# A change to a kernel

A Trainium2 kernel in Tile. Each change is traced through the code before it is run; then its result is given, and at the end why.

## The inputs

From the reference program:

~~~python
kernel_name = 'mk_gnn_ffn_d4_gnn_r8_5af5a5'
~~~

The reference program's inputs, by name, type and shape:

~~~text
x: float32 [1250, 512]
src: int32 [20000]
dst: int32 [20000]
edge_attr_4: float32 [20000, 4]
L0_gnn_W: float32 [512, 512]
L0_gnn_b: float32 [512]
L0_ffn_gate_w: float32 [8, 512]
L0_ffn_gate_b: float32 [8]
L0_ffn_w1: float32 [8, 512, 2048]
L0_ffn_b1: float32 [8, 2048]
L0_ffn_w2: float32 [8, 2048, 512]
L0_ffn_b2: float32 [8, 512]
L1_gnn_W: float32 [512, 512]
L1_gnn_W_edge: float32 [4, 512]
L1_gnn_att_src: float32 [4, 128]
L1_gnn_att_dst: float32 [4, 128]
L1_gnn_att_edge: float32 [4, 128]
L1_gnn_bias: float32 [512]
L1_gnn_gamma: float32 [512]
L1_gnn_beta: float32 [512]
L1_ffn_Wr: float32 [512, 8]
L1_ffn_br: float32 [8]
L1_ffn_W1: float32 [8, 512, 256]
L1_ffn_b1: float32 [8, 256]
L1_ffn_W2: float32 [8, 256, 512]
L1_ffn_b2: float32 [8, 512]
L2_gnn_W1: float32 [512, 1024]
L2_gnn_att_src1: float32 [4, 256]
L2_gnn_att_dst1: float32 [4, 256]
L2_gnn_b1: float32 [1024]
L2_gnn_W2: float32 [1024, 1024]
L2_gnn_att_src2: float32 [4, 256]
L2_gnn_att_dst2: float32 [4, 256]
L2_gnn_b2: float32 [1024]
L2_gnn_fcW: float32 [1024, 512]
L2_gnn_fcb: float32 [512]
L2_ffn_gfc1_w: float32 [512, 512]
L2_ffn_gfc1_b: float32 [512]
L2_ffn_gfc2_w: float32 [8, 512]
L2_ffn_gfc2_b: float32 [8]
L2_ffn_W1: float32 [256, 512]
L2_ffn_b1: float32 [256]
L2_ffn_W2: float32 [512, 256]
L2_ffn_b2: float32 [512]
L2_ffn_ln_g: float32 [512]
L2_ffn_ln_b: float32 [512]
L2_ffn_tv_W1: float32 [8, 256, 512]
L2_ffn_tv_b1: float32 [8, 256]
L2_ffn_tv_W2: float32 [8, 512, 256]
L2_ffn_tv_b2: float32 [8, 512]
L2_ffn_tv_ln_g: float32 [8, 512]
L2_ffn_tv_ln_b: float32 [8, 512]
L3_gnn_W_self: float32 [512, 512]
L3_gnn_W_neigh: float32 [512, 512]
L3_gnn_bias: float32 [512]
L3_gnn_gamma: float32 [512]
L3_gnn_beta: float32 [512]
L3_ffn_W_router: float32 [512, 32]
L3_ffn_b_router: float32 [32]
L3_ffn_W_up: float32 [8, 512, 1365]
L3_ffn_b_up: float32 [8, 1365]
L3_ffn_W_down: float32 [32, 1365, 512]
L3_ffn_b_down: float32 [32, 512]
~~~

## The kernel

This version passes the check below. Parts that the changes do not touch are left out, as marked.

~~~python
from contextlib import ExitStack
import concourse.bass as bass
import concourse.tile as tile
from concourse import mybir
from concourse._compat import with_exitstack
from concourse.masks import make_identity
F32 = mybir.dt.float32
F16 = mybir.dt.float16
BF16 = mybir.dt.bfloat16
I32 = mybir.dt.int32
U32 = mybir.dt.uint32
U16 = mybir.dt.uint16
AF = mybir.ActivationFunctionType
OP = mybir.AluOpType
AX = mybir.AxisListType
ds = bass.ds
N = 1250
E = 20000
D = 512
P = 125
NT = N // P
# ... lines 22 to 29 left out
class Net:
    def __init__(self, ctx, tc, a):
        self.ctx, self.tc, self.nc, self.a = ctx, tc, tc.nc, a
        nc = self.nc
        self.psum = ctx.enter_context(tc.tile_pool(name="psum", bufs=8, space=bass.MemoryType.PSUM))
        self.wst = ctx.enter_context(tc.tile_pool(name="wst", bufs=4))
# ... lines 36 to 39 left out
        self.iota = c.tile([128, N], F16, name="iota")
        nc.gpsimd.iota(self.iota, pattern=[[1, N]], base=0, channel_multiplier=0,
# ... lines 42 to 47 left out
        self.X = c.tile([P, NT, D], F32, name="X")
        self.CT = c.tile([P, NT, N], U16, name="CT")
# ... lines 50 to 52 left out
        self.wa = [c.tile([128, kt, 8], F32, name=f"wa{j}") for j, kt in ((1, 4), (2, 8))]
        self.mbd = tc.dram_tile([N, N], BF16, name="mbd")
    def pool(self, ctx, name, bufs=1):
        return ctx.enter_context(self.tc.tile_pool(name=name, bufs=bufs))
    def bank(self, name):
        return self.psum.tile([128, 512], F32, name=name, tag="b")
    def weights(self, src, p, n, name):
        w = self.wst.tile([128, 2048], F32, name=name, tag="w")
        dst = w[:p, :n]
        if len(src.shape) == 3:
            dst = dst.rearrange("p (k n) -> p k n", k=src.shape[1])
        self.nc.sync.dma_start(dst, src)
        return dst
# ... lines 66 to 69 left out
    def copy(self, out, in_):
        self.flip ^= 1
        if self.flip:
            self.nc.scalar.copy(out, in_)
        else:
            self.nc.vector.tensor_copy(out, in_)
    def rsqrt(self, pool, out, v, name):
# ... lines 77 to 80 left out
        nc.vector.reciprocal(out, s)
# ... lines 82 to 85 left out
    def layernorm(self, pool, out, x, name):
# ... lines 87 to 94 left out
        r = pool.tile([P, NT], F32, name=name + "_r")
# ... lines 96 to 99 left out
        for i in range(NT):
            if i % 2:
                nc.scalar.activation(out[:, i, :], x[:, i, :], AF.Identity,
                                     bias=nmr[:, i:i + 1], scale=r[:, i:i + 1])
# ... lines 104 to 106 left out
    def transposed(self, out, x, k0=0, kn=4):
        for c0, cn in CHUNKS:
            for k in range(kn):
                ps = self.bank("xt_ps")
                for i in range(cn // P):
                    self.nc.tensor.transpose(ps[:, i * P:(i + 1) * P],
                                             x[:, c0 // P + i, k * 128:(k + 1) * 128], self.ident[:P, :P])
                self.copy(out[:, k0 + k, c0:c0 + cn], ps[:, :cn])
    def normed(self, ctx, name, transposed=True):
        pool = self.pool(ctx, name)
        XN = pool.tile([P, NT, D], F32, name=name + "_xn")
        self.layernorm(pool, XN, self.X, name)
        XNT = None
        if transposed:
            XNT = pool.tile([128, 4, N], F32, name=name + "_xnt")
            self.transposed(XNT, XN)
        return XN, XNT
    def prelude(self):
        nc, tc, a = self.nc, self.tc, self.a
        X, ES, SI = self.X, self.ES, self.SI
        with ExitStack() as ctx:
# ... lines 128 to 134 left out
            nc.gpsimd.dma_start(X, a["x"].rearrange("(t p) d -> p t d", p=P))
# ... lines 136 to 153 left out
            nc.vector.tensor_reduce(blk, ge[:, 1:NT, :].rearrange("p b j -> p j b"), AX.X, OP.add)
# ... lines 155 to 179 left out
            add = p.tile([P, NT], F32, name="add")
            nc.vector.scalar_tensor_tensor(add, start[:P, :], float(GS), ps[:P, 0:NT], OP.mult, OP.add)
            nc.vector.tensor_scalar(add, add, -1.0, None, OP.add)
            nc.vector.tensor_tensor(scan, scan, add[:, :, None].to_broadcast([P, NT, EJ]), OP.add)
            nc.vector.tensor_tensor(scan, scan, oh, OP.mult)
            pos = p.tile([P, EJ], F32, name="pos")
            nc.vector.tensor_reduce(pos, scan.rearrange("p b j -> p j b"), AX.X, OP.add)
# ... lines 187 to 211 left out
        with ExitStack() as ctx:
            p = self.pool(ctx, "cnt")
            q = self.pool(ctx, "cnt2", bufs=6)
            C = p.tile([P, NT, N], F32, name="C")
# ... lines 216 to 218 left out
            cols = [(0, 512), (512, 512), (1024, N - 1024)]
            for g in range(NG):
                b = nc.vector.value_load(self.bgrp[0:1, g:g + 1], min_val=0, max_val=NT - 1)
                pss = [self.bank(f"c_ps{i}") for i in range(3)]
                for k in range(4):
# ... lines 224 to 226 left out
                    ohs = q.tile([128, N], F16, name="ohs")
                    nc.vector.tensor_scalar(ohs, self.iota, ES[:, t, 0:1], None, OP.is_equal)
                    for i, (c0, cn) in enumerate(cols):
                        nc.tensor.matmul(pss[i][:P, :cn], lhsT=ohd, rhs=ohs[:, c0:c0 + cn],
                                         start=k == 0, stop=k == 3)
                for i, (c0, cn) in enumerate(cols):
                    dst = C[:, ds(b, 1), c0:c0 + cn]
                    nc.vector.tensor_tensor(dst, dst, pss[i][:P, None, :cn], OP.add)
            deg = p.tile([P, NT], F32, name="deg")
            nc.vector.tensor_reduce(deg, C, AX.X, OP.add)
# ... lines 237 to 239 left out
            nc.vector.reciprocal(self.rdeg, d3)
            for t in range(NT):
                mb = q.tile([P, N], BF16, name="mb")
                nc.vector.tensor_scalar(mb, C[:, t, :], 0.0, -BIG, OP.is_equal, OP.mult)
                nc.gpsimd.dma_start(self.mbd[t * P:(t + 1) * P, :], mb)
            for s in range(NT):
                for c0, cn in CHUNKS:
                    ps = self.bank("ct_ps")
                    for i in range(cn // P):
                        nc.tensor.transpose(ps[:P, i * P:(i + 1) * P],
                                            C[:, c0 // P + i, s * P:(s + 1) * P], self.ident[:P, :P])
                    self.copy(self.CT[:, s, c0:c0 + cn], ps[:P, :cn])
    def l0_gnn(self):
        nc, a, X = self.nc, self.a, self.X
        with ExitStack() as ctx:
# ... lines 255 to 257 left out
            w = self.weights(a["L0_gnn_W"].rearrange("(k p) n -> p k n", p=128), 128, 2048, "g0w")
            bb = self.rowbc(p, a["L0_gnn_b"], D, "g0b")
            H = p.tile([P, NT, D], F32, name="g0h")
            for i in range(NT):
# ... lines 262 to 265 left out
                nc.scalar.activation(H[:, i, :], ps[:P, :], AF.Copy, scale=self.dinv[:, i:i + 1])
            for i in range(NT):
                ct = self.counts(q, i, "g0ct")
                ps = self.bank("g0_ps2")
                for s in range(NT):
                    nc.tensor.matmul(ps[:P, :], lhsT=ct[:, s, :], rhs=H[:, s, :],
# ... lines 272 to 275 left out
                nc.vector.scalar_tensor_tensor(X[:, i, :], t, 0.0, X[:, i, :], OP.max, OP.add)
    def counts(self, pool, i, name):
        ct = pool.tile([P, NT, P], F32, name=name)
        self.nc.gpsimd.tensor_copy(ct, self.CT[:, :, i * P:(i + 1) * P])
        return ct
    def router(self, ctx, XNT, w, b, ne, name):
# ... lines 282 to 289 left out
        nc.vector.tensor_reduce(mx, lg, AX.X, OP.max)
        nc.vector.tensor_tensor(lg, lg, mx[:, :, None].to_broadcast([P, NT, ne]), OP.subtract)
        nc.scalar.activation(lg, lg, AF.Exp)
        nc.vector.tensor_reduce(mx, lg, AX.X, OP.add)
        nc.vector.reciprocal(mx, mx)
        nc.vector.tensor_tensor(lg, lg, mx[:, :, None].to_broadcast([P, NT, ne]), OP.mult)
        return lg
    def logits(self, out, XNT, w, bias, ne, name):
        nc = self.nc
        ps = self.bank(name + "_ps")
# ... lines 300 to 303 left out
        nc.vector.tensor_tensor(out, ps[:P, :NT * ne].rearrange("p (t e) -> p t e", t=NT),
                                bias[:P, None, :].to_broadcast([P, NT, ne]), OP.add)
    def topk(self, p, wm, ne, k, rows, name, dup=False):
# ... lines 307 to 311 left out
        with ExitStack() as c2:
            q = self.pool(c2, name + "_t")
            wt = q.tile([ne, N], F32, name=name + "_wt")
            for c0, cn in CHUNKS:
                ps = self.bank(name + "_ps")
                for i in range(cn // P):
                    nc.tensor.transpose(ps[:ne, i * P:(i + 1) * P], wm[:, c0 // P + i, :],
                                        self.ident[:P, :P])
                self.copy(wt[:, c0:c0 + cn], ps[:ne, :cn])
# ... lines 321 to 348 left out
    def l0_ffn(self):
        nc, tc, a, X = self.nc, self.tc, self.a, self.X
        ne, cap, hid = 8, 187, 2048
        rows = [(0, 128), (128, cap - 128)]
        xnd = tc.dram_tile([N, D], F32, name="f0xn")
        xd = tc.dram_tile([N, D], F32, name="f0x")
        with ExitStack() as ctx:
# ... lines 356 to 360 left out
            with ExitStack() as c2:
                XN, XNT = self.normed(c2, "f0n")
                nc.gpsimd.dma_start(xnd.rearrange("(t p) d -> p t d", p=P), XN)
                nc.gpsimd.dma_start(xd.rearrange("(t p) d -> p t d", p=P), X)
# ... lines 365 to 374 left out
                for k in range(2):
                    nc.vector.tensor_tensor(mk[:, k], i2[:, :, k:k + 1].to_broadcast([P, NT, ne]),
                                            self.iota[:P, None, :ne].to_broadcast([P, NT, ne]), OP.is_equal)
# ... lines 378 to 382 left out
            for e in range(ne):
                xgt = q.tile([128, 4, cap], F32, name="f0xgt")
                xgs = []
                for r, (r0, rn) in enumerate(rows):
                    xg = q.tile([128, D], F32, name=f"f0xg{r}")
                    self.gather(xg[:rn, :], xnd, idx[:rn, r, e:e + 1])
                    xgs.append(xg)
                for k in range(4):
                    ps = self.bank("f0_ps")
                    for r, (r0, rn) in enumerate(rows):
                        nc.tensor.transpose(ps[:, r0:r0 + rn], xgs[r][:rn, k * 128:(k + 1) * 128],
                                            self.ident[:rn, :rn])
                    self.copy(xgt[:, k, :], ps[:, :cap])
                ht = q.tile([128, hid // 128, cap], F32, name="f0ht")
                w1 = a["L0_ffn_w1"][e].rearrange("(k p) (c n) -> c p k n", p=128, c=4)
                for c in range(4):
                    w = self.weights(w1[c], 128, 2048, "f0w1")
                    for f in range(4):
# ... lines 401 to 405 left out
                        nc.scalar.activation(ht[:, ft, :], ps[:, :cap], AF.Gelu, bias=b1[:, e, ft:ft + 1])
                w2 = a["L0_ffn_w2"][e].rearrange("(c f p) n -> c p f n", p=128, c=4)
                acc = [self.bank(f"f0_ps2{r}") for r in range(2)]
                for c in range(4):
                    w = self.weights(w2[c], 128, 2048, "f0w2")
                    for f in range(4):
                        for r, (r0, rn) in enumerate(rows):
                            nc.tensor.matmul(acc[r][:rn, :], lhsT=ht[:, 4 * c + f, r0:r0 + rn],
                                             rhs=w[:, f, :], start=c == 0 and f == 0, stop=False)
                for r, (r0, rn) in enumerate(rows):
# ... lines 416 to 420 left out
            nc.gpsimd.dma_start(X, xd.rearrange("(t p) d -> p t d", p=P))
    def l1_gnn(self):
        nc, tc, a, X, ES, SI = self.nc, self.tc, self.a, self.X, self.ES, self.SI
        nh, ch = 4, 128
        tw = nh * (ch + 1) + nh
        t1 = tc.dram_tile([N, tw], F32, name="t1")
        with ExitStack() as ctx:
# ... lines 428 to 432 left out
            with ExitStack() as c2:
                _, XNT = self.normed(c2, "g1n")
                q = self.pool(c2, "g1q")
                w = self.weights(a["L1_gnn_W"].rearrange("(k p) n -> p k n", p=128), 128, 2048, "g1w")
                att = q.tile([128, 3, D], F32, name="g1att")
                for j, nm in enumerate(("L1_gnn_att_src", "L1_gnn_att_dst", "L1_gnn_att_edge")):
# ... lines 439 to 443 left out
                for k in range(4):
                    for j in range(2):
                        nc.vector.tensor_tensor(tmp, w[:, k, :], att[:, j, :], OP.mult)
                        nc.vector.tensor_reduce(wa[:, k, j * nh:(j + 1) * nh],
                                                tmp.rearrange("p (h c) -> p h c", h=nh), AX.X, OP.add)
# ... lines 449 to 453 left out
                for k in range(4):
                    nc.vector.tensor_tensor(tmp, we[:, k, :], att[:, 2, :], OP.mult)
                    nc.vector.tensor_reduce(wf[:, k, :], tmp.rearrange("p (h c) -> p h c", h=nh),
                                            AX.X, OP.add)
# ... lines 458 to 464 left out
                es = q.tile([128, 4], F32, name="g1es")
                nc.vector.tensor_reduce(es, ES[:, :, 2:6].rearrange("p t k -> p k t"), AX.X, OP.add)
                ps = self.bank("g1_ps0")
                nc.tensor.matmul(ps[:, 0:4], lhsT=self.ones, rhs=es, start=True, stop=True)
# ... lines 469 to 482 left out
                for i in range(NT):
# ... lines 484 to 487 left out
                    self.copy(ACC[:, i, :, 0:ch], ps[:P, :].rearrange("p (h c) -> p h c", h=nh))
# ... lines 489 to 492 left out
                nc.vector.tensor_tensor(M, M, al[:P].to_broadcast([P, NT, nh]), OP.add)
# ... lines 494 to 496 left out
            with ExitStack() as c2:
                q = self.pool(c2, "g1f")
                q2 = self.pool(c2, "g1f2", bufs=2)
# ... lines 500 to 504 left out
                nc.vector.reciprocal(den, den)
                O = q.tile([P, NT, D], F32, name="g1o")
                ps = self.bank("g1_ps3")
                for i in range(NT):
                    ov = O[:, i, :].rearrange("p (h c) -> p h c", h=nh)
                    nc.vector.tensor_tensor(ov, ACC[:, i, :, 0:ch],
                                            den[:, i, :, None].to_broadcast([P, nh, ch]), OP.mult)
# ... lines 512 to 515 left out
                nc.vector.tensor_scalar(mu, ps, 1.0 / N, None, OP.mult)
                ps = self.bank("g1_ps4")
                for i in range(NT):
                    nc.vector.tensor_tensor(O[:, i, :], O[:, i, :], mu[:P, :], OP.subtract)
                    sq = q2.tile([P, D], F32, name="g1sq")
# ... lines 521 to 523 left out
                nc.vector.tensor_scalar(var, ps, 1.0 / N, EPS, OP.mult, OP.add)
# ... lines 525 to 527 left out
                for i in range(NT):
                    nc.vector.tensor_tensor(O[:, i, :], O[:, i, :], rs[:P, :], OP.mult)
                    nc.vector.tensor_tensor(X[:, i, :], X[:, i, :], bet[:P, :], OP.add)
                    nc.vector.tensor_tensor(X[:, i, :], X[:, i, :], O[:, i, :], OP.add)
    def l1_ffn(self):
        nc, tc, a, X = self.nc, self.tc, self.a, self.X
# ... lines 534 to 536 left out
        with ExitStack() as ctx:
# ... lines 538 to 543 left out
            nc.sync.dma_start(xs.rearrange("(g p) d -> p g d", p=128), z[:, None, :].to_broadcast([128, ng, D]))
# ... lines 545 to 559 left out
            i1 = p.tile([P, NT], F32, name="f1i1")
            nc.vector.tensor_copy(i1, i8[:, :, 0])
            mk = p.tile([P, ne, NT], F32, name="f1mk")
            nc.vector.tensor_tensor(mk, i1[:, None, :].to_broadcast([P, ne, NT]),
                                    self.iota[:P, :ne, None].to_broadcast([P, ne, NT]), OP.is_equal)
# ... lines 565 to 585 left out
            nc.vector.tensor_tensor(eg, self.iota[0:1, :ng, None].to_broadcast([1, ng, ne]),
                                    gend[0:1, None, :].to_broadcast([1, ng, ne]), OP.is_ge)
            es = p.tile([1, ng], F32, name="f1es")
            nc.vector.tensor_reduce(es, eg, AX.X, OP.add)
            nc.vector.tensor_scalar(es, es, float(ne - 1), None, OP.min)
            ei = p.tile([1, ng], I32, name="f1ei")
            nc.vector.tensor_copy(ei, es)
            nc.vector.tensor_tensor(gend, gend, gn, OP.subtract)
            nc.vector.tensor_tensor(inc, inc, tot, OP.subtract)
            nc.vector.scalar_tensor_tensor(inc, gend[:, :, None].to_broadcast([P, ne, NT]), 128.0, inc,
                                           OP.mult, OP.add)
            nc.vector.tensor_tensor(inc.rearrange("p e t -> p (e t)"), inc.rearrange("p e t -> p (e t)"),
                                    ps[:P, :ne * NT], OP.add)
            nc.vector.tensor_tensor(inc, inc, mk, OP.mult)
            pos = p.tile([P, NT], F32, name="f1pos")
            nc.vector.tensor_reduce(pos, inc.rearrange("p e t -> p t e"), AX.X, OP.add)
            posi = p.tile([P, NT], I32, name="f1posi")
            nc.vector.tensor_copy(posi, pos)
            for i in range(NT):
                st = nc.gpsimd.indirect_dma_start(
                    out=xs, out_offset=bass.IndirectOffsetOnAxis(ap=posi[:, i:i + 1], axis=0),
                    in_=XN[:, i, :], in_offset=None)
                tc.declare_no_dep(st.ins, group="f1xs", reason="every node has its own row")
                tc.add_to_no_dep_group("f1xs", st.ins)
            wsz = 4 * hid + 2 * D + 2
            for g in range(ng):
                r = nc.sync.value_load(ei[0:1, g:g + 1], min_val=0, max_val=ne - 1)
                w = w4.tile([128, wsz], F32, name="f1w")
                nc.sync.dma_start(w, a["L1_ffn_w"][ds(r, 1), :, :].rearrange("o p n -> (o p) n"))
                b2 = w4.tile([128, D], F32, name="f1b2")
                nc.sync.dma_start(b2, a["L1_ffn_b2"][ds(r, 1), :].to_broadcast([128, D]))
                xg = w4.tile([128, D], F32, name="f1xg")
                nc.scalar.dma_start(xg, xs[g * 128:(g + 1) * 128, :])
                w1 = w[:, :4 * hid].rearrange("p (k n) -> p k n", k=4)
                w2 = w[:, 4 * hid:4 * hid + 2 * D].rearrange("p (k n) -> p k n", k=2)
                ps = self.bank("f1_ps2")
                for k in range(4):
                    nc.tensor.transpose(ps[:, k * 128:(k + 1) * 128], xg[:, k * 128:(k + 1) * 128], self.ident)
                xt = q.tile([128, 4, 128], F32, name="f1xt")
                self.copy(xt.rearrange("p k n -> p (k n)"), ps)
                ps = self.bank("f1_ps3")
                for f in range(2):
                    for k in range(4):
                        nc.tensor.matmul(ps[:, f * 128:(f + 1) * 128], lhsT=w1[:, k, f * 128:(f + 1) * 128],
                                         rhs=xt[:, k, :], start=k == 0, stop=k == 3)
                h = q.tile([128, 2, 128], F32, name="f1h")
                for f in range(2):
                    nc.scalar.activation(h[:, f, :], ps[:, f * 128:(f + 1) * 128], AF.Relu,
                                         bias=w[:, wsz - 2 + f:wsz - 1 + f])
                ps = self.bank("f1_ps4")
                for f in range(2):
                    nc.tensor.matmul(ps, lhsT=h[:, f, :], rhs=w2[:, f, :], start=f == 0, stop=f == 1)
                y = q.tile([128, D], F32, name="f1y")
                nc.vector.tensor_tensor(y, ps, b2, OP.add)
                nc.scalar.dma_start(ys[g * 128:(g + 1) * 128, :], y)
            q2 = self.pool(ctx, "f1o", bufs=4)
            for i in range(NT):
                o = q2.tile([P, D], F32, name="f1og")
                self.gather(o, ys, posi[:, i:i + 1])
                nc.vector.tensor_tensor(X[:, i, :], X[:, i, :], o, OP.add)
    def row_to_dram(self, pool, dst, src, n, name):
        row = pool.tile([8, N], F32, name=name, tag="row")[:n, :]
        for c0, cn in CHUNKS:
            ps = self.bank(name + "_ps")
            for i in range(cn // P):
                self.nc.tensor.transpose(ps[:n, i * P:(i + 1) * P], src[:, c0 // P + i, :], self.ident[:P, :P])
            self.copy(row[:, c0:c0 + cn], ps[:n, :cn])
        self.nc.gpsimd.dma_start(dst, row)
    def gat(self, HT, H, kt, wa, W, bias, name):
        nc, tc = self.nc, self.tc
        nh = 4
        thirds = [(0, 417), (417, 417), (834, 416)]
        asd = tc.dram_tile([2 * nh, N], F32, name=name + "_as")
        qd = tc.dram_tile([2 * nh, N], F32, name=name + "_qd")
        with ExitStack() as ctx:
            p = self.pool(ctx, name)
            bc = p.tile([128, 2 * nh], F32, name=name + "_b")
            nc.gpsimd.dma_start(bc, bias)
            AC = p.tile([P, NT, 2 * nh], F32, name=name + "_ac")
            A8 = p.tile([P, NT, nh], F32, name=name + "_a8")
            A2 = p.tile([P, NT, nh], F32, name=name + "_a2")
# ... lines 667 to 672 stand in the diff
            pss = [self.bank(f"{name}_ps{c}") for c in range(3)]
            for k in range(kt):
                for c, (c0, cn) in enumerate(thirds):
                    nc.tensor.matmul(pss[c][:2 * nh, :cn], lhsT=wa[:, k, :], rhs=HT[:, k, c0:c0 + cn],
                                     start=k == 0, stop=k == kt - 1)
            for c, (c0, cn) in enumerate(thirds):
                nc.scalar.copy(rows[:, c0:c0 + cn], pss[c][:2 * nh, :cn])
            nc.sync.dma_start(asd, rows)
            asb = []
            for h in range(nh):
                t = qa.tile([P, N], F32, name=name + "_asb")
                nc.gpsimd.dma_start(t, asd[h:h + 1, :].to_broadcast([P, N]))
                asb.append(t)
            ps = self.bank(name + "_ps4")
            for i in range(NT):
                nc.tensor.transpose(ps[:P, i * 8:i * 8 + 8], rows[:, i * P:(i + 1) * P], self.ident[:8, :8])
            nc.vector.tensor_copy(AC, ps[:P, :NT * 8].rearrange("p (t e) -> p t e", t=NT))
            nc.vector.tensor_scalar(A8, AC[:, :, 0:nh], 0.8, None, OP.mult)
            nc.vector.tensor_scalar(A2, AC[:, :, 0:nh], 0.2, None, OP.mult)
            def maxima(h0):
                for i in range(NT):
                    mb = qm.tile([P, N], BF16, name=name + "_mb")
                    for r0, r1 in ((0, 112), (112, P)):
                        nc.sync.dma_start(mb[r0:r1, :], self.mbd[i * P + r0:i * P + r1, :])
                    for h in (h0, h0 + 1):
                        junk = qt.tile([P, N], F32, name=name + "_t")
                        nc.vector.tensor_tensor_reduce(junk, mb, asb[h], 1.0, -3e38, OP.add, OP.max,
                                                       accum_out=mx[:, i, h:h + 1])
                m, d, q = mx[:, :, h0:h0 + 2], AC[:, :, nh + h0:nh + h0 + 2], Q[:, :, h0:h0 + 2, :]
                nc.vector.tensor_tensor(m, m, d, OP.add)
                nc.vector.scalar_tensor_tensor(m, m, 0.2, m, OP.mult, OP.max)
                nc.vector.tensor_tensor(q[:, :, :, 0], d, m, OP.subtract)
                nc.vector.scalar_tensor_tensor(q[:, :, :, 1], d, 0.2, m, OP.mult, OP.subtract)
            def turned(h0):
                q = Q[:, :, h0:h0 + 2, :]
                qr = qa.tile([4, N], F32, name=name + "_asb")
                for c0, cn in CHUNKS:
                    ps = self.bank(name + "_ps5")
                    for i in range(cn // P):
                        nc.tensor.transpose(ps[:4, i * P:(i + 1) * P],
# ... lines 713 to 777 stand in the diff
            p = self.pool(ctx, "g2")
            HT = p.tile([128, 8, N], F32, name="g2ht")
            with ExitStack() as c2:
                q = self.pool(c2, "g2n")
                XN = q.tile([P, NT, D], F32, name="g2xn")
                self.layernorm(q, XN, X, "g2")
                self.transposed(HT, XN)
            with ExitStack() as c2:
                q = self.pool(c2, "g2h")
                H = q.tile([P, NT, 4 * 256], F32, name="g2hh")
                for j, kt in ((1, 4), (2, 8)):
                    self.gat(HT, H, kt, self.wa[j - 1], a[f"L2_gnn_W{j}"], a[f"L2_gnn_b{j}"], f"g2{j}")
            with ExitStack() as c2:
                q = self.pool(c2, "g2f")
                fb = self.rowbc(q, a["L2_gnn_fcb"], D, "g2fb")
                for i in range(NT):
# ... lines 794 to 805 stand in the diff
        with ExitStack() as ctx:
            XN, XNT = self.normed(ctx, "f2n")
            p = self.pool(ctx, "f2")
            q = self.pool(ctx, "f2q", bufs=2)
            gb1 = p.tile([128, 4], F32, name="f2gb1")
            nc.gpsimd.dma_start(gb1, a["L2_ffn_gfc1_b"])
            g2w = p.tile([128, 4, ne], F32, name="f2g2w")
            nc.gpsimd.dma_start(g2w, a["L2_ffn_gfc2_w"].rearrange("(k p) e -> p k e", p=128))
            g2b = self.rowbc(p, a["L2_ffn_gfc2_b"], ne, "f2g2b")
            g2c = p.tile([ne, 1], F32, name="f2g2c")
            nc.gpsimd.dma_start(g2c, a["L2_ffn_gfc2_b"].rearrange("(e o) -> e o", o=1))
            b1 = p.tile([128, 2], F32, name="f2b1")
            nc.gpsimd.dma_start(b1, a["L2_ffn_b1"])
            tb1 = p.tile([128, ne, 2], F32, name="f2tb1")
            nc.gpsimd.dma_start(tb1, a["L2_ffn_tv_b1"])
            tb2 = p.tile([ne + 1, D], F32, name="f2tb2")
            nc.gpsimd.dma_start(tb2[:ne, :], a["L2_ffn_tv_b2"])
            nc.gpsimd.dma_start(tb2[ne:ne + 1, :], a["L2_ffn_b2"].rearrange("(o d) -> o d", o=1))
            lnw = []
            for nm in ("g", "b"):
                base = self.rowbc(p, a["L2_ffn_ln_" + nm], D, "f2ln" + nm)
                tv = p.tile([ne, D], F32, name="f2tv" + nm)
                nc.gpsimd.dma_start(tv, a["L2_ffn_tv_ln_" + nm])
                nc.vector.tensor_tensor(tv, tv, base[:ne, :], OP.subtract)
                ps = self.bank("f2_ps0")
                nc.tensor.matmul(ps, lhsT=self.ones[:ne, :], rhs=tv, start=True, stop=True)
                nc.vector.scalar_tensor_tensor(base, ps, 0.03, base, OP.mult, OP.add)
                lnw.append(base)
            w = self.weights(a["L2_ffn_gfc1_w"].rearrange("(k p) n -> p k n", p=128), 128, 2048, "f2gw")
            gs = p.tile([128, 4, len(CHUNKS)], F32, name="f2gs")
            for f in range(4):
                for c, (c0, cn) in enumerate(CHUNKS):
                    ps = self.bank("f2_ps1")
                    for k in range(4):
                        nc.tensor.matmul(ps[:, :cn], lhsT=w[:, k, f * 128:(f + 1) * 128], rhs=XNT[:, k, c0:c0 + cn],
                                         start=k == 0, stop=k == 3)
                    junk = q.tile([128, 512], F32, name="f2junk")
                    nc.scalar.activation(junk[:, :cn], ps[:, :cn], AF.Relu, bias=gb1[:, f:f + 1],
                                         accum_out=gs[:, f, c:c + 1])
            gm = p.tile([128, 4], F32, name="f2gm")
            nc.vector.tensor_reduce(gm, gs, AX.X, OP.add)
            nc.vector.tensor_scalar(gm, gm, 1.0 / N, None, OP.mult)
            ps = self.bank("f2_ps2")
            for k in range(4):
                nc.tensor.matmul(ps[:, :ne], lhsT=gm[:, k:k + 1].to_broadcast([128, 128]), rhs=g2w[:, k, :],
                                 start=k == 0, stop=k == 3)
            g = p.tile([128, ne], F32, name="f2g")
            nc.vector.tensor_tensor(g, ps[:, :ne], g2b, OP.add)
            ps = self.bank("f2_ps3")
            for k in range(4):
                nc.tensor.matmul(ps[:ne, 0:1], lhsT=g2w[:, k, :], rhs=gm[:, k:k + 1], start=k == 0, stop=k == 3)
            gc = p.tile([ne, 1], F32, name="f2gc")
            nc.vector.tensor_tensor(gc, ps[:ne, 0:1], g2c, OP.add)
            g9 = p.tile([ne + 1, 128], F32, name="f2g9")
            nc.vector.memset(g9, 1.0)
            nc.vector.tensor_copy(g9[:ne, :], gc.to_broadcast([ne, 128]))
            for e in range(ne):
                nc.vector.scalar_tensor_tensor(b1, tb1[:, e, :], g[:, e:e + 1], b1, OP.mult, OP.add)
            wm = []
            for nm, kt in (("W1", 4), ("W2", 2)):
                m = p.tile([128, 4 * hid], F32, name="f2m" + nm)
                nc.sync.dma_start(m.rearrange("p (k n) -> p k n", k=kt),
                                  a["L2_ffn_" + nm].rearrange("(k p) n -> p k n", p=128))
                tvs = a["L2_ffn_tv_" + nm].rearrange("e (k p) n -> e p k n", p=128)
                for e in range(ne):
                    t = self.weights(tvs[e], 128, 4 * hid, "f2tv")
                    mv = m.rearrange("p (k n) -> p k n", k=kt)
                    nc.vector.scalar_tensor_tensor(mv, t, g[:, e:e + 1], mv, OP.mult, OP.add)
                wm.append(m.rearrange("p (k n) -> p k n", k=kt))
            h = p.tile([128, 2, N], F32, name="f2h")
            for c0, cn in CHUNKS:
                for f in range(2):
                    ps = self.bank("f2_ps4")
                    for k in range(4):
                        nc.tensor.matmul(ps[:, :cn], lhsT=wm[0][:, k, f * 128:(f + 1) * 128],
                                         rhs=XNT[:, k, c0:c0 + cn], start=k == 0, stop=k == 3)
                    nc.scalar.activation(h[:, f, c0:c0 + cn], ps[:, :cn], AF.Relu, bias=b1[:, f:f + 1])
            for i in range(NT):
                ps = self.bank("f2_ps5")
                for f in range(2):
# ... lines 886 to 890 left out
    def add_normed(self, pool, h, gamma, beta, name):
        nc, X = self.nc, self.X
        self.layernorm(pool, h, h, name)
        for i in range(NT):
            nc.vector.tensor_tensor(h[:, i, :], h[:, i, :], gamma[:P, :], OP.mult)
            nc.gpsimd.tensor_tensor(X[:, i, :], X[:, i, :], beta[:P, :], OP.add)
            nc.vector.tensor_tensor(X[:, i, :], X[:, i, :], h[:, i, :], OP.add)
    def l3_gnn(self):
        nc, a = self.nc, self.a
        with ExitStack() as ctx:
# ... lines 901 to 903 left out
            wn = self.weights(a["L3_gnn_W_neigh"].rearrange("(k p) n -> p k n", p=128), 128, 2048, "g3wn")
            ws = self.weights(a["L3_gnn_W_self"].rearrange("(k p) n -> p k n", p=128), 128, 2048, "g3ws")
# ... lines 906 to 910 left out
            for i in range(NT):
# ... lines 912 to 915 left out
                self.copy(Y[:, i, :], ps[:P, :])
            h = p.tile([P, NT, D], F32, name="g3h")
            for i in range(NT):
                ps = self.bank("g3_ps1")
                for k in range(4):
                    nc.tensor.matmul(ps[:P, :], lhsT=XNT[:, k, i * P:(i + 1) * P], rhs=ws[:, k, :],
                                     start=k == 0, stop=False)
                nc.tensor.matmul(ps[:P, :], lhsT=self.ones[0:1, :P], rhs=bb, start=False, stop=True)
                nc.scalar.copy(h[:, i, :], ps[:P, :])
# ... lines 925 to 932 left out
    def l3_ffn(self, out):
        nc, tc, a, X = self.nc, self.tc, self.a, self.X
# ... lines 935 to 938 left out
        xnd = tc.dram_tile([N, D], F32, name="f3xn")
        with ExitStack() as ctx:
# ... lines 941 to 944 left out
            with ExitStack() as c2:
                XN, XNT = self.normed(c2, "f3n")
                nc.gpsimd.dma_start(xnd.rearrange("(t p) d -> p t d", p=P), XN)
                nc.gpsimd.dma_start(out.rearrange("(t p) d -> p t d", p=P), X)
# ... lines 949 to 953 left out
            def gathered(g):
                xgt[g] = q.tile([128, 4, gs * k], F32, name="f3xgt")
                xgs = []
                for j in range(gs):
# ... lines 958 to 960 left out
                    xgs.append(xg)
                for c in range(4):
# ... lines 963 to 966 left out
                    self.copy(xgt[g][:, c, :], ps[:, :gs * k])
            def up(g, c):
# ... lines 969 to 973 left out
                w = self.weights(a["L3_ffn_W_up"][g, :, 4 * f0 * 128:4 * (f0 * 128 + cn)], 128, 4 * cn, "f3wu")
                w = w.rearrange("p (k n) -> p k n", k=4)
                for f in range(f0, min(f0 + 4, nf)):
# ... lines 977 to 981 left out
                    nc.scalar.activation(ht[g][:fr[f], f, :], ps[:fr[f], :gs * k], AF.Silu,
                                         bias=bu[:fr[f], g, f:f + 1])
            def down(g, ph):
# ... lines 985 to 989 left out
                ws = []
                for j in range(j0, j0 + 2):
# ... lines 992 to 998 left out
                    ws.append(w)
                for f in range(f0, f1):
                    n = 128 if f < nf - 1 else fr[-1] + 1
                    for h in range(2):
                        j = j0 + h
                        nc.tensor.matmul(ps[64 * h:64 * h + k, :], lhsT=ht[g][:n, f, j * k:(j + 1) * k],
                                         rhs=ws[h][:n, f - f0, :], start=f == 0, stop=f == nf - 1)
# ... lines 1006 to 1023 left out
    def l1_edges(self, ctx, ACC, AM, AE, t1):
        nc, tc, ES, SI = self.nc, self.tc, self.ES, self.SI
        nh, ch, nb = 4, 128, 7
# ... lines 1027 to 1035 left out
        with ExitStack() as c3:
# ... lines 1037 to 1061 left out
            nc.vector.tensor_scalar(T[:, :, 0:nb], bt[:, None, :].to_broadcast([128, nh, nb]), C, None, OP.mult)
            nc.vector.tensor_scalar(T[:, :, nb:2 * nb], bt[:, None, :].to_broadcast([128, nh, nb]), -C, C,
# ... lines 1064 to 1076 left out
        def onehot(g):
            oh = q4.tile([128, 4, P], F32, name="oh")
            nc.vector.tensor_tensor(oh, self.iota[:, None, :P].to_broadcast([128, 4, P]),
                                    ES[:, 4 * g:4 * g + 4, 1:2].to_broadcast([128, 4, P]), OP.is_equal)
# ... lines 1081 to 1092 left out
        def turned(g):
# ... lines 1094 to 1101 left out
            nc.scalar.copy(R, pc[:nr + 3 * nh, :GS])
            ohT = q.tile([P, GS], F32, name="ohT")
            nc.scalar.copy(ohT, ps[:P, :])
            v["R"], v["ohT"] = R, ohT
        def spread(g):
            v = st[g]
            v["mx"] = []
            for h in range(nh):
                ps = self.bank("mx_ps")
                nc.tensor.matmul(ps[:P, :], lhsT=SEL[:, h, :], rhs=v["R"], start=True, stop=True)
                v["mx"].append(ps)
        def maxima(g):
            v = st[g]
            gm = q.tile([P, nh], F32, name="gm")
            for h in range(nh):
                nc.vector.tensor_reduce(gm[:, h:h + 1], v["mx"][h][:P, :], AX.X, OP.max)
# ... lines 1118 to 1128 left out
            nc.scalar.activation(co, co, AF.Exp)
# ... lines 1130 to 1137 left out
        def weights_of(g):
# ... lines 1139 to 1144 left out
            nc.scalar.activation(ex, ex, AF.Exp)
            v["ex"] = ex
        def scaled(g):
            v = st[g]
            gv = v["G"][:, :, 0:nh * (ch + 1)].rearrange("p k (h c) -> p k h c", h=nh)
            nc.vector.tensor_tensor(gv[:, 0], gv[:, 0], v["ex"][:, 0, :, None].to_broadcast([128, nh, ch + 1]), OP.mult)
# ... lines 1151 to 1161 left out
        def added(g):
            v = st.pop(g)
            for h in range(nh):
                dst = ACC[:, ds(v["b"], 1), h, :]
                c0 = (h % 2) * (ch + 1)
                nc.vector.scalar_tensor_tensor(dst, dst, v["co"][:, h:h + 1],
                                               v["ac"][h // 2][:P, None, c0:c0 + ch + 1], OP.mult, OP.add)
# ... lines 1169 to 1172 left out
        ctx.enter_context(tc.manual_schedule(engines={E.DVE, E.Activation, E.PE}))
# ... lines 1174 to 1191 left out
    def l2_scores(self):
        nc, a = self.nc, self.a
        with ExitStack() as ctx:
            p = self.pool(ctx, "wa")
            for j, (wa, kt) in enumerate(zip(self.wa, (4, 8))):
# ... lines 1197 to 1199 left out
                nb = 2048 // (kt * 128)
                for b0 in range(0, 8, nb):
                    w = self.weights(a[f"L2_gnn_WT{j + 1}"][b0 // nb], 128, 2048, "wa_w")
                    w = w.rearrange("p (b k) -> p b k", b=nb)
                    for h in range(b0 // 2, (b0 + nb) // 2):
                        for k in range(kt):
# ... lines 1206 to 1209 left out
                v = ps[:, :kt * 8].rearrange("p (k h j) -> p k j h", k=kt, h=4)
                for jj in range(2):
                    nc.scalar.copy(wa[:, :, 4 * jj:4 * jj + 4], v[:, :, jj, :])
# ... lines 1213 to 1227 left out
def _layout_l3(i):
# ... lines 1229 to 1237 left out
    i["L3_ffn_W_down_last"] = np.concatenate([wd[:, full:], i.pop("L3_ffn_b_down")[:, None, :]], axis=1)
def _layout_l1f(i):
    import numpy as np
    w1, w2, b1 = i.pop("L1_ffn_W1"), i.pop("L1_ffn_W2"), i.pop("L1_ffn_b1")
# ... lines 1242 to 1246 left out
def _layout_l2(i):
    import numpy as np
    for j in (1, 2):
# ... lines 1250 to 1254 left out
        att = [i.pop(f"L2_gnn_att_{t}{j}").reshape(8, 128).T for t in ("src", "dst")]
# ... lines 1256 to 1281 left out
def kernel(**inputs):
# ... lines 1283 to 1291 left out
    out = nc.dram_tensor("out_0_dram", (N, D), F32, kind="ExternalOutput").ap()
# ... lines 1293 to 1296 left out
~~~

## The check

Each version is built for the chip and then run in the instruction-level simulator with its race detector on. The run must end, and the outputs must be finite and agree with the reference within bounds. A version can fail by a data race, a semaphore race, a deadlock, NaN or inf, wrong values, a read of memory that it has not written, or a refusal by the build. The simulator fills memory that was never written with NaN and refuses most reads of bytes that still belong to an earlier tile. Tile gives a tile its slot at its first write; tiles of one tag take their slots in the order in which the code first writes them, while other ready work may be reordered; a deadlock over slots is found when the kernel is built.

## Change 1, to the kernel above

~~~diff
--- before.py
+++ after.py
@@ -667,6 +667,8 @@
             Q = p.tile([P, NT, nh, 2], F32, name=name + "_q")
             mx = p.tile([P, NT, nh], F32, name=name + "_mx")
             rows = self.wst.tile([128, 2048], F32, name=name + "_rows", tag="w")[:2 * nh, :N]
+            tiny = p.tile([128, 1], F32, name=name + "_tiny")
+            nc.vector.memset(tiny, 1e-16)
             qa = self.pool(ctx, name + "a", bufs=3)
             qm = self.pool(ctx, name + "m", bufs=2)
             qt = self.pool(ctx, name + "t", bufs=3)
@@ -713,65 +715,78 @@
                                             q[:, c0 // P + i].rearrange("p h j -> p (h j)"), self.ident[:P, :P])
                     nc.scalar.copy(qr[:, c0:c0 + cn], ps[:4, :cn])
                 nc.sync.dma_start(qd[2 * h0:2 * h0 + 4, :], qr)
-            def projected(hf):
-                ws = [self.weights(W[hf, g], 128, 2048, name + "w").rearrange("p (k n) -> p k n", k=4)
-                      for g in range(kt // 4)]
-                for i in range(NT):
+            ws = [[self.weights(W[hf, g], 128, 2048, name + "w").rearrange("p (k n) -> p k n", k=4)
+                   for g in range(kt // 4)] for hf in range(2)]
+            def projected(hf, i0, i1):
+                for i in range(i0, i1):
                     ps = self.bank(name + "_ps6")
                     for k in range(kt):
-                        nc.tensor.matmul(ps[:P, :], lhsT=HT[:, k, i * P:(i + 1) * P], rhs=ws[k // 4][:, k % 4, :],
+                        nc.tensor.matmul(ps[:P, :], lhsT=HT[:, k, i * P:(i + 1) * P], rhs=ws[hf][k // 4][:, k % 4, :],
                                          start=k == 0, stop=k == kt - 1)
                     nc.scalar.copy(H[:, i, hf * D:(hf + 1) * D], ps[:P, :])
             maxima(0)
-            projected(0)
+            projected(0, 0, NT)
+            projected(1, 0, 3)
             turned(0)
             maxima(2)
-            projected(1)
-            q1 = self.pool(ctx, name + "e")
-            sums = q1.tile([P, N], F32, name=name + "_sum")
+            projected(1, 3, NT)
+            sums = p.tile([P, N], F32, name=name + "_sum")
             q2 = self.pool(ctx, name + "r", bufs=2)
-            def finish(h, accs):
-                hs = [HT[:, 2 * h + f, :] for f in range(2)]
+            qb, es, accs = {}, {}, {}
+            def terms(h):
+                qb[h] = []
+                for j in range(2):
+                    t = self.wst.tile([128, 2048], F32, name=name + "_qb", tag="w")[:P, :N]
+                    nc.sync.dma_start(t, qd[2 * h + j:2 * h + j + 1, :].to_broadcast([P, N]))
+                    qb[h].append(t)
+            def exponentials(h, s):
+                e = es[h, s] = qt.tile([P, N], F32, name=name + "_t")
+                nc.vector.scalar_tensor_tensor(e, qb[h][0], A8[:, s, h:h + 1], qb[h][1], OP.add, OP.max)
+                nc.scalar.activation(e, e, AF.Exp, bias=A2[:, s, h:h + 1])
+                nc.vector.scalar_tensor_tensor(e, e, 1.0, self.CT[:, s, :], OP.min, OP.mult)
+            def aggregated(h, s):
+                e = es.pop((h, s))
+                if s == 0:
+                    accs[h] = [[self.bank(f"{name}_acc{f}{c}") for c in range(3)] for f in range(2)]
+                for f in range(2):
+                    for c, (c0, cn) in enumerate(thirds):
+                        nc.tensor.matmul(accs[h][f][c][:, :cn], lhsT=H[:, s, h * 256 + f * 128:h * 256 + (f + 1) * 128],
+                                         rhs=e[:, c0:c0 + cn], start=s == 0, stop=s == NT - 1)
+                if s == 0:
+                    nc.gpsimd.tensor_copy(sums, e)
+                else:
+                    nc.gpsimd.tensor_tensor(sums, sums, e, OP.add)
+            def evacuated(h):
+                for f in range(2):
+                    for c, (c0, cn) in enumerate(thirds):
+                        nc.scalar.copy(HT[:, 2 * h + f, c0:c0 + cn], accs[h][f][c][:, :cn])
+            def finish(h):
                 for c, (c0, cn) in enumerate(thirds):
                     ps = self.bank(name + "_ps7")
                     nc.tensor.matmul(ps[:, :cn], lhsT=self.ones[:P, :], rhs=sums[:, c0:c0 + cn], start=True, stop=True)
-                    r = q2.tile([128, 417], F32, name=name + "_r")
-                    nc.vector.tensor_scalar(r[:, :cn], ps[:, :cn], 1e-16, None, OP.add)
-                    nc.vector.reciprocal(r[:, :cn], r[:, :cn])
+                    r = q2.tile([128, 417], F32, name=name + "_r")[:, :cn]
+                    nc.scalar.activation(r, ps[:, :cn], AF.Identity, bias=tiny)
+                    nc.vector.reciprocal(r, r)
+                    o = HT[:, 2 * h:2 * h + 2, c0:c0 + cn]
+                    nc.vector.tensor_tensor(o, o, r[:, None, :].to_broadcast([128, 2, cn]), OP.mult)
                     for f in range(2):
-                        o = hs[f][:, c0:c0 + cn]
-                        nc.vector.tensor_tensor(o, o, r[:, :cn], OP.mult)
-                        nc.scalar.activation(o, o, AF.Relu, bias=bc[:, 2 * h + f:2 * h + f + 1])
-            last = None
-            for h in range(nh):
-                qb = []
-                for j in range(2):
-                    t = self.wst.tile([128, 2048], F32, name=name + "_qb", tag="w")[:P, :N]
-                    nc.gpsimd.dma_start(t, qd[2 * h + j:2 * h + j + 1, :].to_broadcast([P, N]))
-                    qb.append(t)
-                accs = [[self.bank(f"{name}_acc{f}{c}") for c in range(3)] for f in range(2)]
-                for s in range(NT):
-                    e = qt.tile([P, N], F32, name=name + "_t")
-                    nc.vector.scalar_tensor_tensor(e, qb[0], A8[:, s, h:h + 1], qb[1], OP.add, OP.max)
-                    nc.scalar.activation(e, e, AF.Exp, bias=A2[:, s, h:h + 1])
-                    nc.vector.scalar_tensor_tensor(e, e, 1.0, self.CT[:, s, :], OP.min, OP.mult)
-                    for f in range(2):
-                        for c, (c0, cn) in enumerate(thirds):
-                            nc.tensor.matmul(accs[f][c][:, :cn], lhsT=H[:, s, h * 256 + f * 128:h * 256 + (f + 1) * 128],
-                                             rhs=e[:, c0:c0 + cn], start=s == 0, stop=s == NT - 1)
-                    if s == 0 and h == 1:
+                        nc.scalar.activation(o[:, f], o[:, f], AF.Relu, bias=bc[:, 2 * h + f:2 * h + f + 1])
+            steps = [(h, s) for h in range(nh) for s in range(NT)]
+            terms(0)
+            exponentials(0, 0)
+            for n, (h, s) in enumerate(steps):
+                if s == 0 and h + 1 < nh:
+                    if h == 1:
                         turned(2)
-                    if s == 0 and last is not None:
-                        finish(*last)
-                    if s == 0:
-                        nc.gpsimd.tensor_copy(sums, e)
-                    else:
-                        nc.gpsimd.tensor_tensor(sums, sums, e, OP.add)
-                for f in range(2):
-                    for c, (c0, cn) in enumerate(thirds):
-                        nc.scalar.copy(HT[:, 2 * h + f, c0:c0 + cn], accs[f][c][:, :cn])
-                last = (h, accs)
-            finish(*last)
+                    terms(h + 1)
+                if n + 1 < len(steps):
+                    exponentials(*steps[n + 1])
+                aggregated(h, s)
+                if s == 0 and h > 0:
+                    finish(h - 1)
+                if s == NT - 1:
+                    evacuated(h)
+            finish(nh - 1)
     def l2_gnn(self):
         nc, a, X = self.nc, self.a, self.X
         with ExitStack() as ctx:
@@ -794,12 +809,17 @@
                     nc.gpsimd.tensor_tensor(X[:, i, :], X[:, i, :], fb[:P, :], OP.add)
                 fw = a["L2_gnn_fcW"].rearrange("(c k p) n -> c p k n", c=2, p=128)
                 ws = [self.weights(fw[c], 128, 2048, "g2fw") for c in range(2)]
-                for i in range(NT):
-                    ps = self.bank("g2_ps")
-                    for k in range(8):
-                        nc.tensor.matmul(ps[:P, :], lhsT=HT[:, k, i * P:(i + 1) * P], rhs=ws[k // 4][:, k % 4, :],
-                                         start=k == 0, stop=k == 7)
-                    nc.vector.tensor_tensor(X[:, i, :], X[:, i, :], ps[:P, :], OP.add)
+                for tiles in (range(0, 6), range(6, NT)):
+                    pss = {}
+                    for ks in (range(0, 6), range(6, 8)):
+                        for i in tiles:
+                            if i not in pss:
+                                pss[i] = self.bank("g2_ps")
+                            for k in ks:
+                                nc.tensor.matmul(pss[i][:P, :], lhsT=HT[:, k, i * P:(i + 1) * P],
+                                                 rhs=ws[k // 4][:, k % 4, :], start=k == 0, stop=k == 7)
+                    for i in tiles:
+                        nc.vector.tensor_tensor(X[:, i, :], X[:, i, :], pss[i][:P, :], OP.add)
     def l2_ffn(self):
         nc, a, X = self.nc, self.a, self.X
         ne, hid = 8, 256
~~~

### Trace

1. The hunks, in order.
 - Hunk 1 adds `tiny`, a [128, 1] F32 tile in pool `p`, set to 1e-16.
 - Hunk 2a loads all `ws` weight tiles (tag "w", `bufs=4`) before `maxima(0)`, and `projected` takes a tile range.
 - Hunk 2b moves `sums` from pool `q1` to `p`.
 - Hunk 2c splits the head loop into `terms` (two tag "w" tiles, DMA moved from gpsimd to sync), `exponentials` (`_t`, `bufs=3`), `aggregated` (six banks, plus the updates of `sums`), `evacuated` (banks to HT) and `finish` (reads `sums`, scales HT).
 - Hunk 2d is the driver over `steps`, 40 pairs (h, s).
 - Hunk 3 regroups the last fc matmul into 6 + 4 banks with k split 6 + 2.

2. `tiny`: is it written before it is read? `nc.vector.memset(tiny, 1e-16)` precedes `bias=tiny` in program order, and Tile adds the wait between the engines. A [128, 1] per-partition bias is a legal activation operand, and both sides cover 128 partitions. Closed.

3. Tag "w", four slots: can the build find a cycle? With kt=8 the first writes come in the order rows, ws[0][0], ws[0][1], ws[1][0], ws[1][1], then qb of heads 0 to 3.
 - Five tiles exist before `maxima(0)`. The fifth takes the slot of `rows`, whose readers (the `asd` DMA and the ps4 transposes) are all emitted earlier and wait for no weight.
 - `terms(0)` needs two slots, given up by ws[0] after `projected(0, 0, NT)`.
 - `terms(1)`, emitted at n=0, needs those of ws[1], whose last read is `projected(1, 3, NT)`, also earlier.
 - `terms(2)`, emitted at n=10, needs qb[0]; its last reader `exponentials(0, 9)` was emitted at n=8. `terms(3)` at n=20 needs qb[1], last read at n=18.
 Every release comes from earlier code, so program order itself is a schedule that proceeds.

4. Pool `qa`, three slots: asb[3] waits for asb[0], freed by `maxima(0)`. The first `qr` takes asb[1]'s slot after `maxima(0)`, and the second `qr` takes asb[2]'s or the first `qr`'s after `maxima(2)`, whichever is released first. All are emitted before the tile that needs them.

5. Tag `_t`, three slots: at step n, `exponentials(*steps[n + 1])` is written before `aggregated(h, s)` consumes the current one, so two tiles are live. The third slot belongs to step n-1, read by matmuls and gpsimd emitted earlier. No cycle.

6. PSUM, eight banks: `accs[h]` takes six at s=0; `accs[h-1]` was drained by `evacuated(h - 1)` at the step before. `turned(2)` runs at n=10 ahead of accs[1], after that drain. `finish` runs with two banks left and asks for three ps7 in turn; the third waits for the activation that reads the first, and that activation needs only `ps` and `tiny`. The banks suffice. Each `start=s == 0` group has its own bank, so no clear of written-bits reaches another group.

7. qd rows: `turned(0)` writes rows 0..3, read by `terms(0)` and `terms(1)`. `turned(2)` writes rows 4..7 at n=10 just before `terms(2)` reads rows 4 and 5. The call order supplies the data before each read.

8. `sums`: does `finish(h - 1)` still read head h-1's total? There is one tile, `sums = p.tile([P, N], F32, ...)`, for all heads.
 - n=0, (0,0): `aggregated` runs `nc.gpsimd.tensor_copy(sums, e)`; sums = e(0,0).
 - n=5, (0,5): `tensor_tensor(sums, sums, e, OP.add)`; sums covers tiles 0..5 of head 0.
 - n=9, (0,9): sums is the full head 0 total; `evacuated(0)` copies the banks to HT. Nothing reads sums here.
 - n=10, (1,0): `aggregated(1, 0)` is called first. Its s == 0 branch runs `nc.gpsimd.tensor_copy(sums, e)`, so the head 0 total is replaced by e(1,0). Only then does `if s == 0 and h > 0: finish(h - 1)` call `finish(0)`, whose matmul has `rhs=sums[:, c0:c0 + cn]`.
 The removed code had `finish(*last)` before `nc.gpsimd.tensor_copy(sums, e)` in the same s == 0 block. That order is now reversed.
 Tile tracks the accesses in the order traced, so the matmul waits for the copy and reads e(1,0). There is no data race; the value is deterministically wrong. The same happens at n=20 and n=30 for heads 1 and 2. Only `finish(nh - 1)`, after the loop, reads a proper total.

9. How large is the error? The denominator for heads 0..2 becomes the column sum of one source tile of another head. `e = min(exp, 1) * CT[:, s, :]` is exactly 0 where the edge count is 0. There are 20000 edges over 1250 nodes, about 16 per node, or about 1.6 per destination from one tile of 125 sources. If the edges are spread fairly evenly, roughly a fifth of the destinations have none from tile 0. For those the matmul gives 0, `AF.Identity` with `tiny` gives 1e-16, and the reciprocal is 1e16. The numerator in HT is the full head sum, normally nonzero. HT therefore holds values near 1e16 after the first gat, with Relu keeping the positive ones.

10. What follows from that? `l2_gnn` calls `gat` for j=1 then j=2 on the same HT, with no layernorm between.
 - In j=2 the attention logits are near 1e16. `AF.Exp` is evaluated for every source-destination pair, non-edges included, and the shift is only the maximum over real neighbours. A non-neighbour larger by 1e16 gives exp = inf. `OP.min` with 1.0 clamps it, yet an inf has been on the way.
 - The same wrong denominators then divide H near 1e16 by about 1e-16, giving about 1e32 in HT and, after fc, in X.
 - `normed(ctx, "f2n")` takes a layernorm of X. A variance from squares of 1e32 passes the F32 limit of 3.4e38 and becomes inf. The interior of `rsqrt` and `layernorm` is left out; what printed lines show is `nc.vector.reciprocal(out, s)` with further lines after it. Whether those give 0 or NaN is not settled, but inf arises either way.

11. The remaining places. `o = HT[:, 2 * h:2 * h + 2, c0:c0 + cn]` against `r[:, None, :]` broadcast to [128, 2, cn] matches in shape, and `o[:, f]` is [128, cn]. `evacuated(h)` overwrites HT after `projected` has read it, with the dependencies tracked. In the fc hunk, six banks open, then four: two free ones and two freed by X adds emitted earlier. Each bank sees start at k=0, stop at k=7, so the split sums the same eight terms.

12. Weighing: slots, banks and operands hold up, so build and run should end. The certain fault, on every schedule, is the overwrite of `sums` before `finish(h - 1)`. It would be plain wrong values if the wrong denominators stayed away from zero; with exact zeros in a sparse tile they fall to 1e-16, and two gats in a row pass the F32 range. The forecast is a failure by inf or NaN, with finite wrong values as the second possibility.

Verdict before the run: it produces NaN or inf (chance of passing: 2 in 100).

### Result

The version produced NaN or inf.

~~~text
NonfiniteError: dt.float32@g22_t_13656_set:[[1250, 125], [1, 1250]]_acted has 111 nonfinite elements, 0.07104%
~~~

## Trying a fix

Step 8 found this fault and step 10 its path. `g22_t` is the `_t` tile of the second gat, [125, 1250]; `acted` fits the `AF.Exp` output, and 111 of 156250 elements is 0.07104%. `finish(h - 1)` must read `sums` before the s == 0 copy, with the new head's matmuls still ahead.

~~~diff
--- before.py
+++ after.py
@@ -754,4 +754,6 @@
                                          rhs=e[:, c0:c0 + cn], start=s == 0, stop=s == NT - 1)
                 if s == 0:
+                    if h > 0:
+                        finish(h - 1)
                     nc.gpsimd.tensor_copy(sums, e)
                 else:
@@ -783,6 +785,4 @@
                     exponentials(*steps[n + 1])
                 aggregated(h, s)
-                if s == 0 and h > 0:
-                    finish(h - 1)
                 if s == NT - 1:
                     evacuated(h)
~~~

The copy into `sums` is now traced after the three matmuls of `finish(h - 1)`, so it waits for them and each head gets its own total. No tile is added: six accumulators plus two ps7 banks still fill eight, and `e` stays in its `_t` slot slightly longer, with only the next `e` live beside it. The residual risk is a second fault in the refactored slots or the regrouped fc that the overflow hid; it looks small. Chance of passing: 92 in 100.

The patched version passed the check.

The run confirms that reading `sums` before the s == 0 copy removes the nonfinite values; the patched version was not run on a chip. The patch cures the fault and keeps the new head's matmuls ahead of `finish(h - 1)`. It gives up only the copy's freedom to run before the `finish` matmuls, which the kernel before the change lacked too. No run tested the fc hunk alone.

## Why change 1 failed

Tile orders a write and a read of the same bytes of a tile as the code writes them, so a read written after an overwrite waits for the new data. Before the change, `finish(*last)` stood ahead of `nc.gpsimd.tensor_copy(sums, e)` and protected the total. A chip would be harmed too, since that order carries wrong denominators there as well (not run).

The trace in hindsight. Step 8 decided it and holds. Step 10 named the second gat's `AF.Exp` on pairs without an edge; the result confirms nonfinite values in that gat, but does not say which pairs they belong to.

Step 8 says `finish(*last)` stood "in the same s == 0 block"; it stood in a separate `if s == 0 and last is not None:` just before. The order claimed is right.

Step 4's "All are emitted before the tile that needs them" is false for asb[3]: its DMA is written in the loop before `maxima(0)`, whose reads free asb[0]. It is no deadlock, since `maxima(0)` needs only asb[0] and asb[1] and can be scheduled ahead; change 1 does not touch that order.

Step 6's "needs only `ps` and `tiny`" leaves out the `_r` slot that the activation writes. The earlier users of that slot are written before it, so no cycle follows.

Step 9's even spread of edges is a guess, and step 10's path through `rsqrt` and `layernorm` rests on left-out lines; the failing run stopped earlier, so the overflow in `f2n` was not reached. Step 12's doubt about merely finite wrong values is settled. The patched version passed with the slots and banks that steps 3 to 6 weighed, and no second fault showed.

To carry over. When a rewrite moves an accumulator's reset or the read of its total, trace the first trip of the next group and check that the previous total is read before the reset, or that the reset goes to another tile. An ordered but late read raises no race, only wrong values.
